# A change to a kernel

A Trainium2 kernel in Tile for eight cores. Each change is traced through the code before it is run; then its result is given, and at the end why.

## The inputs

From the reference program:

~~~python
kernel_name = 'mk_xattn_seq_d1_seqx_r2_6139e0'
~~~

The reference program's inputs, by name, type and shape, before any split over the cores:

~~~text
x: bfloat16 [4, 1024, 512]
ctx_1024: bfloat16 [4, 1024, 512]
L0_xattn_qkv_w: bfloat16 [1536, 512]
L0_xattn_sa_out_w: bfloat16 [512, 512]
L0_xattn_sa_out_b: bfloat16 [512]
L0_xattn_r_w1: bfloat16 [128, 512]
L0_xattn_r_b1: bfloat16 [128]
L0_xattn_r_w2: bfloat16 [1, 128]
L0_xattn_r_b2: bfloat16 [1]
L0_xattn_ca_in_w: bfloat16 [1536, 512]
L0_xattn_ca_in_b: bfloat16 [1536]
L0_xattn_ca_out_w: bfloat16 [512, 512]
L0_xattn_ca_out_b: bfloat16 [512]
L0_xattn_ff_w1: bfloat16 [2048, 512]
L0_xattn_ff_b1: bfloat16 [2048]
L0_xattn_ff_w2: bfloat16 [512, 2048]
L0_xattn_ff_b2: bfloat16 [512]
L0_xattn_n1_g: bfloat16 [512]
L0_xattn_n1_b: bfloat16 [512]
L0_xattn_n2_g: bfloat16 [512]
L0_xattn_n2_b: bfloat16 [512]
L0_xattn_n3_g: bfloat16 [512]
L0_xattn_n3_b: bfloat16 [512]
~~~

## The kernel

This version passes the check below.

~~~python
from contextlib import ExitStack
import concourse.bass as bass
import concourse.tile as tile
from concourse import mybir
from concourse.kernels.custom_comms.mesh import tile_mesh_allgather_device
F32 = mybir.dt.float32
BF = mybir.dt.bfloat16
ACTF = mybir.ActivationFunctionType
ALU = mybir.AluOpType
ENG = mybir.EngineType
EPS = 1e-5
P = "L0_xattn_"
def input_shard_spec():
    return {"ctx_1024": (("core_a", "core_b"), None, None)}
PACK2 = [("r_b1", 1), ("r_w2", 1), ("n2_g", 4), ("n2_b", 4), ("n3_g", 4), ("n3_b", 4), ("ca_in_b", 12),
         ("ff_b1", 16)]
COL = 0.513e-3
def step(pe=0.0, post=(), deps=(), sets=None, mm=0, sc=0, pts=0, free=False):
    return dict(pe=pe, post=post, deps=deps, sets=sets, mm=mm, sc=sc, pts=pts, free=free)
class Sched:
    PTS = 9
    def __init__(self, t0):
        self.eng = {k: t0 for k in "TADP"}
        self.done = {}
        self.mm = [t0, t0]
        self.sc = [t0, t0, t0]
        self.live = 0
        self.tasks = []
    def add(self, gen, prio):
        self.tasks.append([gen, prio, next(gen), 0.0])
    def start(self, task):
        d = task[2]
        if any(k not in self.done for k in d["deps"]) or (d["pts"] and self.live + d["pts"] > self.PTS):
            return None
        r = max([self.done[k] for k in d["deps"]] + [0.0 if d["free"] else task[3]]) + 0.15
        if d["mm"]:
            r = max(r, self.mm[-2] + 0.1)
        if d["sc"]:
            r = max(r, self.sc[-3] + 0.1, self.sc[-2] - 0.2 if d["sc"] == 2 else 0.0)
        if d["pe"]:
            return max(r, self.eng["T"])
        return max([r] + [self.eng[c[0][0]] for c in d["post"] if c[0][0] != "*"])
    def emit(self, task, t):
        d = task[2]
        end = t + d["pe"]
        if d["pe"]:
            self.eng["T"] = end
        choice = 0
        fin = end
        rel = end
        for chain in d["post"]:
            u = end + 0.1
            for k, (e, dur) in enumerate(chain):
                if e == "*":
                    fd, fa = max(u, self.eng["D"]) + dur[0], max(u, self.eng["A"]) + dur[1]
                    choice = 0 if fd <= fa else 1
                    e, u = ("D", fd) if choice == 0 else ("A", fa)
                else:
                    u = max(u, self.eng[e]) + dur
                self.eng[e] = u
                if d["sc"] == 2 and e == "A":
                    self.sc += [u - dur / 2, u]
                if k == 0:
                    rel = max(rel, u)
                u += 0.1
            fin = max(fin, u)
        if d["mm"]:
            self.mm.append(rel)
        if d["sc"] == 1:
            self.sc.append(rel)
        self.live += d["pts"]
        task[3] = fin
        if d["sets"] is not None:
            self.done[d["sets"]] = fin
        try:
            task[2] = task[0].send(choice)
        except StopIteration:
            self.tasks.remove(task)
    def run(self):
        while self.tasks:
            now = self.eng["T"]
            best = None
            for task in self.tasks:
                t = self.start(task)
                if t is None:
                    continue
                key = (max(t, now + 0.05), task[1])
                if best is None or key < best[0]:
                    best = (key, task, t)
            assert best is not None, "schedule is stuck"
            self.emit(best[1], best[2])
def kernel(tc, ins, outs):
    nc = tc.nc
    out = outs[0]
    x = ins["x"]
    ctx = ins["ctx_1024"]
    W = {k[len(P):]: v for k, v in ins.items() if k.startswith(P)}
    pid = nc.partition_id()
    bidx = pid // 2
    h = pid % 2
    with ExitStack() as es:
        cp = es.enter_context(tc.tile_pool(name="cp", bufs=1))
        wk = es.enter_context(tc.tile_pool(name="wk", bufs=3))
        scp = es.enter_context(tc.tile_pool(name="scp", bufs=3, space=bass.MemoryType.PSUM))
        mmp = es.enter_context(tc.tile_pool(name="mmp", bufs=2, space=bass.MemoryType.PSUM))
        def sc_tile(dt=F32):
            return scp.tile([128, 1024 if dt == F32 else 2048], dt, tag="sc", name="sc")
        def mm_tile(dt=F32):
            return mmp.tile([128, 512 if dt == F32 else 1024], dt, tag="mm", name="mm")
        es.enter_context(tc.manual_schedule(engines={ENG.PE, ENG.Activation, ENG.SP, ENG.DVE, ENG.Pool}))
        xall = wk.tile([128, 4, 2, 512], BF, name="xall", tag="big8", bufs=2)
        xv = x.rearrange("b (s j p) d -> b j p s d", j=2, p=128)
        clk = [2.2]
        F = Sched(1.0)
        def arrive(key, us):
            clk[0] += us + 0.2
            F.done[key] = clk[0] + 1.8
        def load_x(s0, s1):
            for s in range(s0, s1):
                arrive(("x", s), 0.75)
            for j, hh in ((0, h), (1, 1 - h)):
                nc.sync.dma_start(out=xall[:, s0:s1, j, :],
                                  in_=xv[bass.ds(bidx, 1), bass.ds(hh, 1)][0, 0][:, s0:s1, :])
        def wT(name, rows, r0=0, tname=None):
            src = W[name]
            t = cp.tile([128, src.shape[1] // 128, rows], BF, name=tname or name)
            nc.sync.dma_start_transpose(out=t[:], in_=src[r0:r0 + rows, :])
            arrive(tname or name, 1.8 * rows * src.shape[1] / (512 * 512))
            return t
        def load_rows(eng, names, tname):
            t = cp.tile([64, 128], BF, name=tname)
            o = 0
            for name, n in names:
                src = W[name] if name != "r_w2" else W[name][0]
                eng.dma_start(out=t[o:o + n, :], in_=src.rearrange("(c p) -> c p", p=128))
                col[name] = (o, n)
                o += n
            return t, o
        load_x(0, 1)
        col = {}
        o = 0
        for name, n in PACK2:
            col[name] = (o, n)
            o += n
        pro1, np1 = load_rows(nc.scalar, [("n1_g", 4), ("n1_b", 4)], "pro1")
        def brow(name, lo, n):
            t = cp.tile([128, n], BF, name=name + "_b%d" % lo)
            nc.gpsimd.dma_start(out=t[:], in_=W[name][lo:lo + n].partition_broadcast(128))
            return t
        pro2, np2 = load_rows(nc.scalar, PACK2, "pro2")
        rb2b = cp.tile([128, 1], BF, name="rb2b")
        nc.scalar.dma_start(out=rb2b[:], in_=W["r_b2"][0:1].partition_broadcast(128))
        F.done["par2"] = 11.0
        wkT = wT("qkv_w", 512, 512, "wkT")
        wqT = wT("qkv_w", 512, 0, "wqT")
        load_x(1, 2)
        wvT = wT("qkv_w", 512, 1024, "wvT")
        x0 = wk.tile([128, 8, 512], BF, name="x0", tag="big8", bufs=2)
        x0v = x[0].rearrange("(t p) d -> p t d", p=128)
        for q in range(2):
            nc.sync.dma_start(out=x0[:, 4 * q:4 * q + 4, :], in_=x0v[:, 4 * q:4 * q + 4, :])
            arrive(("x0", q), 1.6)
        load_x(2, 4)
        rw1T = wT("r_w1", 128)
        ctxT = cp.tile([128, 4, 1024], BF, name="ctxT")
        nc.sync.dma_start_transpose(out=ctxT[:], in_=ctx[0])
        arrive("ctx", 3.6)
        cvT = wT("ca_in_w", 512, 1024, "cvT")
        soT = wT("sa_out_w", 512)
        coT = wT("ca_out_w", 512)
        ckT = wT("ca_in_w", 512, 512, "ckT")
        cqT = wT("ca_in_w", 512, 0, "cqT")
        f1T = wT("ff_w1", 2048)
        f2T = wT("ff_w2", 512)
        ones = cp.tile([128, 512], BF, name="ones")
        nc.vector.memset(ones[:], 1.0)
        mhalf = cp.tile([128, 8], F32, name="mhalf")
        nc.vector.memset(mhalf[:], -0.5)
        hc = cp.tile([128, 2], F32, name="hc")
        nc.vector.memset(hc[:, 0:1], 0.0)
        nc.vector.memset(hc[:, 1:2], 1.0)
        ident = cp.tile([128, 128], BF, name="ident")
        nc.gpsimd.affine_select(out=ident[:], in_=ones[:, 0:128], pattern=[[1, 128]], compare_op=ALU.is_equal,
                                fill=0.0, base=0, channel_multiplier=-1)
        msk = cp.tile([128, 2, 128], BF, name="msk")
        nc.gpsimd.affine_select(out=msk[:, 0, :], in_=ones[:, 0:128], pattern=[[1, 128]], compare_op=ALU.is_ge,
                                fill=0.0, base=0, channel_multiplier=-1)
        ii = cp.tile([128, 4], F32, name="ii")
        nc.gpsimd.iota(ii[:], pattern=[[256, 4]], base=1, channel_multiplier=1, allow_small_or_imprecise_dtypes=True)
        hcol = cp.tile([128, 1], F32, name="hcol")
        nc.vector.tensor_copy(out=hcol[:], in_=hc[:, bass.ds(h, 1)])
        nc.vector.tensor_scalar(out=msk[:, 1, :], in0=ones[:, 0:128], scalar1=hcol[:], scalar2=None, op0=ALU.mult)
        rowinv = cp.tile([128, 4], F32, name="rowinv")
        nc.vector.scalar_tensor_tensor(out=rowinv[:], in0=hcol[:].to_broadcast([128, 4]), scalar=128.0, in1=ii[:],
                                       op0=ALU.mult, op1=ALU.add)
        nc.vector.reciprocal(out=rowinv[:], in_=rowinv[:])
        warm = sc_tile()
        for i in range(18):
            nc.tensor.matmul(warm[:, 0:512], lhsT=ones[:, 0:128], rhs=ones[:], start=True, stop=True)
        par = cp.tile([128, 64], F32, name="par")
        def params(pro, n, o):
            pp = mm_tile(BF)
            nc.tensor.transpose(pp[:, 0:n], pro[0:n, :], ident[0:n, 0:n])
            nc.vector.tensor_copy(out=par[:, o:o + n], in_=pp[:, 0:n])
        def pc(name, base=8):
            return par[:, base + col[name][0]:base + col[name][0] + col[name][1]]
        g1, b1n, rb1, rw2 = pc("n1_g", 0), pc("n1_b", 0), pc("r_b1"), pc("r_w2")
        g2, b2n, g3, b3n = pc("n2_g"), pc("n2_b"), pc("n3_g"), pc("n3_b")
        cibf, fb1 = pc("ca_in_b"), pc("ff_b1")
        def ln_stats(srcs, name):
            n = len(srcs)
            st = wk.tile([128, n, 6], F32, name="st" + name, tag="st%d" % n)
            mv = wk.tile([128, n, 2], F32, name="mv" + name, tag="mv%d" % n)
            for i, s in enumerate(srcs):
                nc.vector.bn_stats(out=st[:, i, :], in_=s)
            for i in range(n):
                nc.vector.bn_aggr(out=mv[:, i, :], in_=st[:, i, :])
            ve = wk.tile([128, n], F32, name="ve" + name, tag="ve%d" % n)
            nc.vector.tensor_scalar(out=ve[:], in0=mv[:, :, 1], scalar1=EPS, scalar2=None, op0=ALU.add)
            rs = wk.tile([128, n], F32, name="rs" + name, tag="rs%d" % n)
            nc.gpsimd.tensor_tensor(out=rs[:], in0=ve[:], in1=mhalf[:, 0:n], op=ALU.pow)
            return mv, rs
        def normalize(dst, src, mv, rs, i):
            nc.vector.tensor_scalar(out=dst, in0=src, scalar1=mv[:, i, 0:1], scalar2=rs[:, i:i + 1],
                                    op0=ALU.subtract, op1=ALU.mult)
        KT = cp.tile([128, 4, 8, 128], BF, name="KT")
        QT = cp.tile([128, 4, 4, 128], BF, name="QT")
        Va = cp.tile([128, 8, 16, 33], BF, name="Va")
        VM = cp.tile([128, 8, 528], BF, name="VM")
        KcT = cp.tile([128, 4, 1024], BF, name="KcT")
        QcT = cp.tile([128, 4, 4, 128], BF, name="QcT")
        Vc = cp.tile([128, 8, 16, 33], BF, name="Vc")
        res = cp.tile([128, 4, 512], F32, name="res")
        denall = cp.tile([128, 2, 4, 16], F32, name="denall")
        nc.gpsimd.memset(Va[:, :, :, 32:33], 1.0)
        def evac(eng, dst, src):
            if eng == 0:
                nc.vector.tensor_copy(out=dst, in_=src)
            else:
                nc.scalar.copy(out=dst, in_=src)
        xns = {}
        def g_ln1(s):
            yield step(post=[[("D", 1.6), ("P", 0.67)]], deps=[("x", s)])
            mv, rs = ln_stats([xall[:, s, j, :] for j in range(2)], "l1%d" % s)
            yield step(post=[[("D", 0.65)]], sets=("xn", s))
            if s % 2 == 0:
                xns[s // 2] = wk.tile([128, 2, 2, 512], BF, name="xn", tag="w4", bufs=2)
            xn = xns[s // 2]
            for j in range(2):
                normalize(xn[:, s % 2, j, :], xall[:, s, j, :], mv, rs, j)
        rst = {}
        def g_rstats():
            st = cp.tile([128, 4, 6], F32, name="rst")
            mv0 = cp.tile([128, 8, 2], F32, name="mv0")
            sq = cp.tile([128, 2, 4], F32, name="rsq")
            for i in range(4):
                yield step(post=[[("A", 1.25)]], deps=[("x0", 0)], sets=("rsA", i))
                junk = wk.tile([128, 512], BF, name="junk", tag="a1", bufs=5)
                nc.scalar.activation(out=junk[:], in_=x0[:, i, :], func=ACTF.Copy, accum_out=sq[:, 0, i:i + 1])
                junk2 = wk.tile([128, 512], BF, name="junk", tag="a1", bufs=5)
                nc.scalar.activation(out=junk2[:], in_=x0[:, i, :], func=ACTF.Square, accum_out=sq[:, 1, i:i + 1])
                yield step(post=[[("D", 0.75)]], deps=[("x0", 1)], free=True, sets=("rsD", i))
                nc.vector.bn_stats(out=st[:, i, :], in_=x0[:, 4 + i, :])
                nc.vector.bn_aggr(out=mv0[:, 4 + i, :], in_=st[:, i, :])
            yield step(post=[[("D", 0.9), ("P", 1.65)]], deps=[("rsA", 3)])
            nc.vector.tensor_scalar(out=sq[:], in0=sq[:], scalar1=1.0 / 512, scalar2=None, op0=ALU.mult)
            nc.vector.tensor_copy(out=mv0[:, 0:4, 0], in_=sq[:, 0, :])
            m2 = cp.tile([128, 4], F32, name="m2")
            nc.vector.tensor_tensor(out=m2[:], in0=sq[:, 0, :], in1=sq[:, 0, :], op=ALU.mult)
            nc.vector.tensor_tensor(out=mv0[:, 0:4, 1], in0=sq[:, 1, :], in1=m2[:], op=ALU.subtract)
            ve = cp.tile([128, 8], F32, name="ve0")
            nc.vector.tensor_scalar(out=ve[:], in0=mv0[:, :, 1], scalar1=EPS, scalar2=None, op0=ALU.add)
            rs0 = cp.tile([128, 8], F32, name="rs0")
            nc.gpsimd.tensor_tensor(out=rs0[:], in0=ve[:], in1=mhalf[:], op=ALU.pow)
            rst["mv"], rst["rs"] = mv0, rs0
        def g_proj(s):
            yield step(pe=0.6, post=[[("D", 0.64)], [("A", 0.9)]], deps=[("xn", s), "par1"], mm=1, sets=("xT", s))
            xn = xns[s // 2][:, s % 2]
            xT = wk.tile([128, 4, 2, 128], BF, name="xT", tag="xT", bufs=2)
            pt = mm_tile(BF)
            for dc in range(4):
                for j in range(2):
                    nc.tensor.transpose(pt[:, (dc * 2 + j) * 128:(dc * 2 + j + 1) * 128],
                                        xn[:, j, dc * 128:(dc + 1) * 128], ident[:])
            for dc in range(4):
                src = pt[:, dc * 256:(dc + 1) * 256].rearrange("p (a b) -> p a b", a=2)
                if dc % 2:
                    nc.scalar.activation(out=xT[:, dc], in_=src, func=ACTF.Identity, scale=g1[:, dc:dc + 1],
                                         bias=b1n[:, dc:dc + 1])
                else:
                    nc.vector.tensor_scalar(out=xT[:, dc], in0=src, scalar1=g1[:, dc:dc + 1],
                                            scalar2=b1n[:, dc:dc + 1], op0=ALU.mult, op1=ALU.add)
            xT_ = [("xT", s)]
            for op in range(2):
                e = yield step(pe=2048 * COL, post=[[("*", (0.6, 0.48))]], deps=xT_ + ["wkT"], mm=1, sets=("K", s, op),
                               free=True)
                ps = mm_tile()
                for o2 in range(2):
                    oc = 2 * op + o2
                    for dc in range(4):
                        nc.tensor.matmul(ps[:, o2 * 256:o2 * 256 + 256], lhsT=wkT[:, dc, oc * 128:(oc + 1) * 128],
                                         rhs=xT[:, dc], start=dc == 0, stop=dc == 3)
                dst = KT[:, 2 * op:2 * op + 2, 2 * s:2 * s + 2, :].rearrange("p a b c -> p a (b c)")
                evac(e, dst, ps[:, 0:512].rearrange("p (a b) -> p a b", a=2))
            e = yield step(pe=2048 * COL, post=[[("*", (0.6, 0.48))]], deps=xT_ + ["wqT"], mm=1, sets=("Q", s), free=True)
            ps = mm_tile()
            for oc in range(4):
                for dc in range(4):
                    nc.tensor.matmul(ps[:, oc * 128:oc * 128 + 128], lhsT=wqT[:, dc, oc * 128:(oc + 1) * 128],
                                     rhs=xT[:, dc, 0, :], start=dc == 0, stop=dc == 3)
            evac(e, QT[:, :, s, :], ps[:, 0:512].rearrange("p (a b) -> p a b", a=4))
            for j in range(2):
                e = yield step(pe=2048 * COL, post=[[("*", (0.6, 0.48))]], deps=xT_ + ["wvT"], mm=1, sets=("V", s, j),
                               free=True)
                pos = 2 * s + j
                ps = mm_tile()
                for dc in range(4):
                    nc.tensor.matmul(ps[:, 0:512], lhsT=xT[:, dc, j, :], rhs=wvT[:, dc, :], start=dc == 0, stop=dc == 3)
                evac(e, Va[:, pos, :, 0:32], ps[:, 0:512].rearrange("p (a b) -> p a b", a=16))
        kpos = cp.tile([128, 4, 2], F32, name="kpos")
        nkeep = cp.tile([128, 4], F32, name="nkeep")
        usc = cp.tile([128, 4], F32, name="usc")
        def hilo(src, n, name):
            t = cp.tile([128, n, 2, 16], BF, name="hl" + name)
            l = cp.tile([128, n, 16], F32, name="hll" + name)
            nc.vector.tensor_copy(out=t[:, :, 0, :], in_=src)
            nc.vector.tensor_tensor(out=l[:], in0=src, in1=t[:, :, 0, :], op=ALU.subtract)
            nc.vector.tensor_copy(out=t[:, :, 1, :], in_=l[:])
            return t
        def g_router():
            yield from g_rstats()
            yield step(pe=1.0, post=[[("D", 2.2)]], deps=["par2"], mm=1)
            mv0, rs0 = rst["mv"], rst["rs"]
            rb2 = cp.tile([128, 1], F32, name="rb2")
            nc.vector.tensor_copy(out=rb2[:], in_=rb2b[:])
            rw = cp.tile([128, 2, 8], F32, name="rw")
            nc.vector.tensor_scalar(out=rw[:, 0, :], in0=rs0[:], scalar1=1.0 / 64, scalar2=None, op0=ALU.mult)
            nc.vector.scalar_tensor_tensor(out=rw[:, 1, :], in0=rw[:, 0, :], scalar=-1.0, in1=mv0[:, :, 0],
                                           op0=ALU.mult, op1=ALU.mult)
            wts = cp.tile([128, 2, 8, 4], BF, name="wts")
            nc.vector.memset(wts[:], 0.0)
            hi = cp.tile([128, 2, 8], BF, name="hi")
            lo = cp.tile([128, 2, 8], F32, name="lo")
            nc.vector.tensor_copy(out=hi[:], in_=rw[:])
            nc.vector.tensor_tensor(out=lo[:], in0=rw[:], in1=hi[:], op=ALU.subtract)
            for b in range(2):
                pr = slice(64 * b, 64 * b + 64)
                nc.vector.tensor_copy(out=wts[pr, :, :, b], in_=hi[pr])
                nc.vector.tensor_copy(out=wts[pr, :, :, 2 + b], in_=lo[pr])
            ps = mm_tile()
            v = ps[:, 0:128].rearrange("p (c t k) -> p c t k", c=4, t=8)
            first = True
            for dc in range(4):
                for t in range(8):
                    nc.tensor.matmul(v[:, dc, t, :], lhsT=x0[:, t, dc * 128:(dc + 1) * 128], rhs=wts[:, 0, t, :],
                                     start=first, stop=False, skip_group_check=True)
                    first = False
                nc.tensor.matmul(ps[:, dc * 32:dc * 32 + 32], lhsT=ones[:, 0:128],
                                 rhs=wts[:, 1].rearrange("p a b -> p (a b)"),
                                 start=False, stop=True, skip_group_check=True)
            xb = cp.tile([128, 4, 8, 4], F32, name="xb")
            nc.vector.tensor_copy(out=xb[:].rearrange("p a b c -> p (a b c)"), in_=ps[:, 0:128])
            xbs = cp.tile([128, 4, 8, 2], F32, name="xbs")
            nc.vector.tensor_tensor(out=xbs[:], in0=xb[:, :, :, 0:2], in1=xb[:, :, :, 2:4], op=ALU.add)
            xbf = xbs[:].rearrange("p a b c -> p a (b c)")
            nc.vector.tensor_tensor(out=xbf, in0=xbf, in1=g1.unsqueeze(2).to_broadcast([128, 4, 16]), op=ALU.mult)
            nc.vector.tensor_tensor(out=xbf, in0=xbf, in1=b1n.unsqueeze(2).to_broadcast([128, 4, 16]), op=ALU.add)
            xbh = hilo(xbf, 4, "x")
            yield step(pe=0.6, post=[[("D", 1.4)]], deps=["r_w1"], mm=1)
            ps = mm_tile()
            for oc in range(4):
                for dc in range(4):
                    nc.tensor.matmul(ps[:, oc * 32:oc * 32 + 32], lhsT=wkT[:, dc, oc * 128:(oc + 1) * 128],
                                     rhs=xbh[:, dc, :, :], start=dc == 0, stop=dc == 3)
            brs = cp.tile([128, 4, 2, 16], F32, name="brs")
            nc.vector.tensor_copy(out=brs[:].rearrange("p a b c -> p (a b c)"), in_=ps[:, 0:128])
            br = cp.tile([128, 4, 16], F32, name="br")
            nc.vector.tensor_tensor(out=br[:], in0=brs[:, :, 0, :], in1=brs[:, :, 1, :], op=ALU.add)
            brh = hilo(br[:], 4, "b")
            yield step(pe=0.6, post=[[("D", 1.4)]], deps=["r_w1"], mm=1)
            ps = mm_tile()
            for oc in range(4):
                nc.tensor.matmul(ps[:, 0:32], lhsT=rw1T[:, oc, :], rhs=brh[:, oc, :, :], start=oc == 0, stop=oc == 3)
            hds = cp.tile([128, 32], F32, name="hds")
            nc.vector.tensor_copy(out=hds[:], in_=ps[:, 0:32])
            hd = cp.tile([128, 1, 16], F32, name="hd")
            nc.vector.tensor_tensor(out=hd[:, 0, :], in0=hds[:, 0:16], in1=hds[:, 16:32], op=ALU.add)
            nc.vector.tensor_scalar(out=hd[:, 0, :], in0=hd[:, 0, :], scalar1=rb1, scalar2=0.0, op0=ALU.add, op1=ALU.max)
            nc.vector.tensor_scalar(out=hd[:, 0, :], in0=hd[:, 0, :], scalar1=rw2, scalar2=None, op0=ALU.mult)
            hdh = hilo(hd[:], 1, "h")
            yield step(pe=0.6, post=[[("D", 3.0)]], mm=1, sets="keep")
            ps = mm_tile()
            nc.tensor.matmul(ps[:, 0:32], lhsT=ones[:, 0:128], rhs=hdh[:, 0, :, :], start=True, stop=True)
            rsb = cp.tile([128, 32], F32, name="rsb")
            nc.vector.tensor_copy(out=rsb[:], in_=ps[:, 0:32])
            rr = cp.tile([128, 16], F32, name="rr")
            nc.vector.scalar_tensor_tensor(out=rr[:], in0=rsb[:, 0:16], scalar=rb2[:], in1=rsb[:, 16:32],
                                           op0=ALU.add, op1=ALU.add)
            nc.vector.tensor_scalar(out=rr[:], in0=rr[:], scalar1=0.0, scalar2=None, op0=ALU.is_gt)
            kt = cp.tile([128, 4, 2], F32, name="kt")
            for b in range(2):
                pr = slice(64 * b, 64 * b + 64)
                nc.vector.tensor_copy(out=kt[pr].rearrange("p a b -> p (a b)"),
                                      in_=rr[pr, :].rearrange("p (t b) -> p t b", b=2)[:, :, b])
            kd = cp.tile([128, 4], F32, name="kd")
            nc.vector.tensor_tensor(out=kd[:], in0=kt[:, :, 1], in1=kt[:, :, 0], op=ALU.subtract)
            nc.vector.tensor_scalar(out=kd[:], in0=kd[:], scalar1=hcol[:], scalar2=None, op0=ALU.mult)
            nc.vector.tensor_tensor(out=kpos[:, :, 0], in0=kt[:, :, 0], in1=kd[:], op=ALU.add)
            nc.vector.tensor_tensor(out=kpos[:, :, 1], in0=kt[:, :, 1], in1=kd[:], op=ALU.subtract)
            nc.vector.tensor_scalar(out=nkeep[:], in0=kpos[:, :, 0], scalar1=-1.0, scalar2=1.0, op0=ALU.mult, op1=ALU.add)
            nc.vector.tensor_tensor(out=usc[:], in0=nkeep[:], in1=rowinv[:], op=ALU.mult)
        VS = cp.tile([128, 3, 16, 32], BF, name="VS")
        VMh = {}
        def mask_V(s):
            for j in range(2):
                pos = 2 * s + j
                nc.vector.tensor_scalar(out=VM[:, pos, :], in0=Va[:, pos].rearrange("p a b -> p (a b)"),
                                        scalar1=kpos[:, s, j:j + 1], scalar2=None, op0=ALU.mult)
            t = wk.tile([128, 528], BF, name="VMh", tag="VMh", bufs=2)
            nc.vector.tensor_scalar(out=t[:], in0=VM[:, 2 * s + 1, :], scalar1=hcol[:], scalar2=None, op0=ALU.mult)
            VMh[s] = t
            nc.gpsimd.tensor_tensor(out=res[:, s, :], in0=xall[:, s, 0, :], in1=sob[:], op=ALU.add)
            if s < 3:
                nc.gpsimd.tensor_tensor(out=VS[:, s], in0=Va[:, 2 * s, :, 0:32], in1=Va[:, 2 * s + 1, :, 0:32], op=ALU.add)
                if s:
                    nc.gpsimd.tensor_tensor(out=VS[:, s], in0=VS[:, s], in1=VS[:, s - 1], op=ALU.add)
        def g_U(s):
            yield step(post=[[("D", 0.85)], [("P", 3.4)]], deps=["keep", ("V", s, 0), ("V", s, 1)], sets=("M", s))
            mask_V(s)
            yield step(pe=1536 * COL, post=[[("D", 0.66)]], mm=1, sets=("U", s))
            ps = mm_tile()
            nc.tensor.matmul(ps[:], lhsT=msk[:, 0, :], rhs=Va[:, 2 * s, :, 0:32], start=True, stop=False)
            if s:
                nc.tensor.matmul(ps[:], lhsT=ones[:, 0:128], rhs=VS[:, s - 1], start=False, stop=False)
            nc.tensor.matmul(ps[:], lhsT=msk[:, 1, :], rhs=Va[:, 2 * s + 1, :, 0:32], start=False, stop=True)
            U = wk.tile([128, 512], BF, name="U", tag="U", bufs=2)
            U_t[s] = U
            nc.vector.tensor_scalar(out=U[:], in0=ps[:], scalar1=usc[:, s:s + 1], scalar2=None, op0=ALU.mult)
        def g_crossK(oc):
            for half in range(2):
                e = yield step(pe=2048 * COL, post=[[("*", (0.66, 0.57))]], deps=["ctx", "ckT", "par2"], mm=1,
                               sets=("Kc", oc, half), free=True)
                ps = mm_tile()
                for dc in range(4):
                    nc.tensor.matmul(ps[:], lhsT=ckT[:, dc, oc * 128:(oc + 1) * 128],
                                     rhs=ctxT[:, dc, 512 * half:512 * half + 512], start=dc == 0, stop=dc == 3)
                dst, bk = KcT[:, oc, 512 * half:512 * half + 512], cibf[:, 4 + oc:5 + oc]
                if e:
                    nc.scalar.activation(out=dst, in_=ps[:], func=ACTF.Identity, bias=bk)
                else:
                    nc.vector.tensor_scalar(out=dst, in0=ps[:], scalar1=bk, scalar2=None, op0=ALU.add)
        cobv = cp.tile([128, 512], F32, name="cobv")
        def g_crossV():
            for k in range(8):
                e = yield step(pe=2048 * COL, post=[[("*", (0.6, 0.48))]], deps=["ctx", "cvT", "vone"], mm=1, sets=("Vc", k),
                               free=True)
                ps = mm_tile()
                for dc in range(4):
                    nc.tensor.matmul(ps[:], lhsT=ctxT[:, dc, k * 128:(k + 1) * 128], rhs=cvT[:, dc, :],
                                     start=dc == 0, stop=dc == 3)
                evac(e, Vc[:, k, :, 0:32], ps[:].rearrange("p (a b) -> p a b", a=16))
        def g_cobv():
            yield step(post=[[("D", 0.6)]], deps=["par2"])
            bvc = cp.tile([128, 4, 128], BF, name="bvc")
            nc.vector.tensor_copy(out=bvc[:], in_=cibf[:, 8:12].unsqueeze(2).to_broadcast([128, 4, 128]))
            yield step(pe=2048 * COL, post=[[("D", 0.6)]], deps=["ca_out_w"], mm=1, sets="cobv")
            ps = mm_tile()
            for t in range(4):
                nc.tensor.matmul(ps[:], lhsT=bvc[:, t, :], rhs=coT[:, t, :], start=t == 0, stop=t == 3)
            nc.vector.tensor_tensor(out=cobv[:], in0=ps[:], in1=cob[:], op=ALU.add)
        def batch(phase, s, t, poss):
            tiles = [sc_tile(), sc_tile()]
            dbl = phase == 0 and s == 0
            n = 4 if dbl else len(poss)
            for tt in range(2 if dbl else 1):
                for jj, pos in enumerate(poss):
                    for i in range(4):
                        pr = slice(32 * i, 32 * i + 32)
                        lhsT = KT[pr, t + tt, pos, :] if phase == 0 else KcT[pr, t, pos * 128:(pos + 1) * 128]
                        q = (QT if phase == 0 else QcT)[pr, t + tt, s, :]
                        o = (i % 2) * 512 + (2 * tt + jj) * 128
                        nc.tensor.matmul(tiles[i // 2][:, o:o + 128], lhsT=lhsT, rhs=q, start=True, stop=True,
                                         tile_position=(32 * i, 0), skip_group_check=True)
            sc = 512.0 ** -0.5 if phase == 0 else 32.0 ** -0.5
            pts = []
            for i in range(2):
                pt = wk.tile([128, 2, 4, 128], BF, name="pt", tag="pt", bufs=9)
                nc.scalar.activation(out=pt[:, :, 0:n, :].rearrange("p a b c -> p a (b c)"),
                                     in_=tiles[i][:].rearrange("p (a b) -> p a b", a=2)[:, :, 0:n * 128],
                                     func=ACTF.Exp, scale=sc)
                if phase == 0 and poss[-1] == 2 * s + 1:
                    for k in (0, 2) if dbl else (n - 2,):
                        w = pt[:, :, k, :]
                        nc.gpsimd.affine_select(out=w, in_=w, pattern=[[0, 2], [1, 128]], compare_op=ALU.is_ge,
                                                fill=0.0, base=0, channel_multiplier=-1)
                pts.append(pt)
            return poss, pts
        attn_t = {}
        U_t = {}
        def pv(phase, s, t, batches):
            off = 2 * (t % 2) if phase == 0 and s == 0 else 0
            accT = mm_tile()
            acc = accT[:, 0:132].rearrange("p (b c) -> p b c", b=4)
            first = True
            n = sum(len(b[0]) for b in batches)
            for i in range(4):
                k = 0
                for poss, pts in batches:
                    for jj, pos in enumerate(poss):
                        hd_ = 4 * t + i
                        if phase:
                            rhs = Vc[:, pos, hd_, :]
                        elif pos == 2 * s + 1:
                            rhs = VMh[s][:, hd_ * 33:hd_ * 33 + 33]
                        else:
                            rhs = VM[:, pos, hd_ * 33:hd_ * 33 + 33]
                        k += 1
                        nc.tensor.matmul(acc[:, i, :], lhsT=pts[i // 2][:, i % 2, jj + off, :], rhs=rhs,
                                         start=first, stop=k == n, skip_group_check=True)
                        first = False
            if (phase, s) not in attn_t:
                attn_t[phase, s] = wk.tile([128, 512], BF, name="attn", tag="a1", bufs=5)
            attn = attn_t[phase, s]
            den = denall[:, phase, s, 4 * t:4 * t + 4]
            rec = wk.tile([128, 4], F32, name="rec", tag="rec")
            av = attn[:, 128 * t:128 * t + 128].rearrange("p (a b) -> p a b", a=4)
            rb = rec[:].unsqueeze(2).to_broadcast([128, 4, 32])
            if phase == 0:
                nc.vector.tensor_scalar(out=den, in0=acc[:, :, 32], scalar1=nkeep[:, s:s + 1], scalar2=None, op0=ALU.add)
                nc.vector.reciprocal(out=rec[:], in_=den)
                nc.vector.tensor_scalar(out=rec[:], in0=rec[:], scalar1=kpos[:, s, 0:1], scalar2=None, op0=ALU.mult)
                tmp = wk.tile([128, 4, 32], F32, name="tmpa", tag="tmpa")
                nc.vector.tensor_tensor(out=tmp[:], in0=acc[:, :, 0:32], in1=rb, op=ALU.mult)
                nc.gpsimd.tensor_tensor(out=av, in0=tmp[:],
                                        in1=U_t[s][:, 128 * t:128 * t + 128].rearrange("p (a b) -> p a b", a=4), op=ALU.add)
            else:
                nc.vector.tensor_copy(out=den, in_=acc[:, :, 32])
                nc.vector.reciprocal(out=rec[:], in_=den)
                nc.vector.tensor_tensor(out=av, in0=acc[:, :, 0:32], in1=rb, op=ALU.mult)
        def transp4(src, eng, g=None, b=None):
            pt = mm_tile(BF)
            for dc in range(4):
                nc.tensor.transpose(pt[:, dc * 128:dc * 128 + 128], src[:, dc * 128:dc * 128 + 128], ident[:])
            o = wk.tile([128, 4, 128], BF, name="tr", tag="tr", bufs=3)
            if g is None:
                evac(eng, o[:].rearrange("p a b -> p (a b)"), pt[:, 0:512])
            else:
                for dc in range(4):
                    if eng:
                        nc.scalar.activation(out=o[:, dc, :], in_=pt[:, dc * 128:dc * 128 + 128], func=ACTF.Identity,
                                             scale=g[:, dc:dc + 1], bias=b[:, dc:dc + 1])
                    else:
                        nc.vector.tensor_scalar(out=o[:, dc, :], in0=pt[:, dc * 128:dc * 128 + 128],
                                                scalar1=g[:, dc:dc + 1], scalar2=b[:, dc:dc + 1], op0=ALU.mult,
                                                op1=ALU.add)
            return o
        def proj_res(phase, s, aT, w):
            ps = mm_tile()
            for t in range(4):
                nc.tensor.matmul(ps[:], lhsT=aT[:, t, :], rhs=w[:, t, :], start=t == 0, stop=t == 3)
            nc.vector.tensor_tensor(out=res[:, s, :], in0=ps[:], in1=res[:, s, :], op=ALU.add)
        def ln_a(s, name):
            return ln_stats([res[:, s, :]], name)
        def ln_b(s, mvrs, bias):
            y = wk.tile([128, 512], BF, name="y", tag="a1", bufs=5)
            normalize(y[:], res[:, s, :], mvrs[0], mvrs[1], 0)
            nc.gpsimd.tensor_tensor(out=res[:, s, :], in0=res[:, s, :], in1=bias[:], op=ALU.add)
            return y
        def g_head(phase, s, w, bias, g, b):
            e = yield step(pe=0.3, post=[[("*", (0.33, 0.48))]], deps=[("att", phase, s)], mm=1)
            aT = transp4(attn_t[phase, s], e)
            yield step(pe=2048 * COL, post=[[("D", 1.75), ("P", 0.55)]], mm=1,
                       deps=["sa_out_w" if phase == 0 else "ca_out_w"])
            proj_res(phase, s, aT, w)
            mvrs = ln_a(s, "l%d" % (2 + phase))
            yield step(post=[[("D", 0.46)], [("P", 1.1)]], deps=["cobv"])
            y = ln_b(s, mvrs, bias)
            e = yield step(pe=0.3, post=[[("*", (1.0, 0.9))]], mm=1)
            return transp4(y, e, g, b)
        def g_chain0(s):
            yT = yield from g_head(0, s, soT, cobv, g2, b2n)
            yield step(pe=2048 * COL, post=[[("D", 0.6)]], mm=1, sets=("Qc", s), deps=["cqT"])
            ps = mm_tile()
            for oc in range(4):
                for dc in range(4):
                    nc.tensor.matmul(ps[:, oc * 128:oc * 128 + 128], lhsT=cqT[:, dc, oc * 128:(oc + 1) * 128],
                                     rhs=yT[:, dc, :], start=dc == 0, stop=dc == 3)
            nc.vector.tensor_tensor(out=QcT[:, :, s, :], in0=ps[:].rearrange("p (a b) -> p a b", a=4),
                                    in1=cibf[:, 0:4].unsqueeze(2).to_broadcast([128, 4, 128]), op=ALU.add)
        ov = out.rearrange("b (s j p) d -> b s p j d", j=2, p=128)
        def g_chain1(s, last):
            yT = yield from g_head(1, s, coT, fb2, g3, b3n)
            hT = None
            hsets = []
            for fq in range(4):
                both = last
                post = [[("D", 0.55)], [("A", 0.55)]] if both else [[("*", (1.03, 1.0))]]
                e = yield step(pe=2048 * COL, post=post, mm=1, deps=["ff_w1"] + ([("yT", s)] if fq else []), free=fq > 0,
                               sets=("h", s, fq))
                if fq == 0:
                    F.done["yT", s] = 0.0
                    hT = wk.tile([128, 16, 128], BF, name="hT", tag="w4", bufs=2)
                ps = mm_tile()
                for f in range(4):
                    fc = 4 * fq + f
                    for dc in range(4):
                        nc.tensor.matmul(ps[:, f * 128:f * 128 + 128], lhsT=f1T[:, dc, fc * 128:(fc + 1) * 128],
                                         rhs=yT[:, dc, :], start=dc == 0, stop=dc == 3)
                for f in range(4):
                    fc = 4 * fq + f
                    if (both and f % 2) or (not both and e):
                        nc.scalar.activation(out=hT[:, fc, :], in_=ps[:, f * 128:f * 128 + 128], func=ACTF.Relu,
                                             bias=fb1[:, fc:fc + 1])
                    else:
                        nc.vector.tensor_scalar(out=hT[:, fc, :], in0=ps[:, f * 128:f * 128 + 128],
                                                scalar1=fb1[:, fc:fc + 1], scalar2=0.0, op0=ALU.add, op1=ALU.max)
                hsets.append(("h", s, fq))
            for lo, hi in ((0, 8), (8, 16)) if not last else ((0, 16),):
                yield step(pe=(hi - lo) * 512 * COL, post=[[("D", 0.6)]], mm=1, deps=hsets + ["ff_w2"])
                ps = mm_tile()
                for fc in range(lo, hi):
                    nc.tensor.matmul(ps[:], lhsT=hT[:, fc, :], rhs=f2T[:, fc, :], start=fc == lo, stop=fc == hi - 1)
                if hi < 16:
                    nc.vector.tensor_tensor(out=res[:, s, :], in0=ps[:], in1=res[:, s, :], op=ALU.add)
            ofin = wk.tile([128, 512], BF, name="ofin", tag="a1", bufs=5)
            nc.vector.tensor_tensor(out=ofin[:], in0=ps[:], in1=res[:, s, :], op=ALU.add)
            every = wk.tile([128, 8, 512], BF, name="every", tag="big8", bufs=2)
            tile_mesh_allgather_device(tc, every[:], ofin[:], "R p f -> S p R f", replica_groups=[list(range(8))])
            for b in range(4):
                nc.sync.dma_start(out=ov[b, s], in_=every[:, 2 * b:2 * b + 2, :])
        groups = [(ph, s, t) for ph in range(2) for s in range(4) for t in range(4)]
        bmap = {}
        def chunks_of(phase, s):
            poss = list(range(2 * s + 2)) if phase == 0 else list(range(8))
            return [poss[i:i + 4] for i in range(0, len(poss), 4)]
        def g_scores():
            for phase, s, t in groups:
                if phase == 0 and s == 0 and t % 2:
                    bmap[phase, s, t] = bmap[phase, s, t - 1]
                    F.done["E", phase, s, t] = F.done["E", phase, s, t - 1]
                    continue
                bmap[phase, s, t] = []
                ch = chunks_of(phase, s)
                for ci, poss in enumerate(ch):
                    if phase == 0:
                        deps = [("K", s, 0), ("K", s, 1), ("Q", s)] if t % 2 == 0 or s else []
                    else:
                        deps = [("Qc", s), ("Kc", t, 0), ("Kc", t, 1)]
                    n = 4 if s == 0 and phase == 0 else len(poss)
                    diag = phase == 0 and ci == len(ch) - 1
                    exp = 2 * (0.05 + n * 0.214)
                    post = [[("A", exp), ("P", 1.45 if s == 0 else 0.75)]] if diag else [[("A", exp)]]
                    yield step(pe=0.22 + 0.066 * n, post=post, deps=deps, sc=2, pts=2, free=True,
                               sets=("E", phase, s, t) if ci == len(ch) - 1 else None)
                    bmap[phase, s, t].append(batch(phase, s, t, poss))
        def g_pv():
            for phase, s, t in groups:
                n = sum(len(c) for c in chunks_of(phase, s))
                deps = [("E", phase, s, t)] + ([("M", s), ("U", s)] if phase == 0 else [("Vc", k) for k in range(8)])
                post = [[("D", 0.85)] + ([("P", 0.4)] if phase == 0 else [])]
                yield step(pe=4 * n * 0.0255 + 0.05, post=post, deps=deps, mm=1, free=True, sets=("pv", phase, s, t))
                pv(phase, s, t, bmap[phase, s, t])
                if not (phase == 0 and s == 0 and t % 2 == 0):
                    F.live -= 2 * len(bmap[phase, s, t])
                if t == 3:
                    F.done["att", phase, s] = max(F.done.get(("pv", phase, s, k), 0.0) for k in range(4))
                    F.add(g_chain0(s) if phase == 0 else g_chain1(s, s == 3), 2 + 0.1 * s if phase == 0 else 4 + 0.1 * s)
        def g_late():
            yield step(post=[[("P", 0.57)]], deps=[("M", 0)], sets="vone")
            nc.gpsimd.memset(Vc[:, :, :, 32:33], 1.0)
        def g_par1():
            yield step(pe=0.1, post=[[("D", 0.1)]], deps=[("x", 0)], mm=1, sets="par1")
            params(pro1, np1, 0)
        def g_par2():
            yield step(pe=0.1, post=[[("D", 0.12)]], deps=[("xT", 0)], mm=1, sets="par2")
            params(pro2, np2, 8)
        del F.done["par2"]
        F.eng["T"] = 6.0
        F.add(g_par1(), 0.5)
        F.add(g_par2(), 2)
        F.add(g_pv(), 0)
        F.add(g_scores(), 1)
        for s in range(4):
            F.add(g_ln1(s), 1.5 + 0.1 * s)
            F.add(g_proj(s), 5 + s)
            F.add(g_U(s), 3 + 0.1 * s)
        F.add(g_router(), 3.5)
        F.add(g_late(), 9)
        F.add(g_cobv(), 9)
        F.add(g_crossV(), 10)
        for oc in range(4):
            F.add(g_crossK(oc), 11 + oc)
        sob = brow("sa_out_b", 0, 512)
        cob = brow("ca_out_b", 0, 512)
        fb2 = brow("ff_b2", 0, 512)
        F.run()
~~~

## The check

Each version is built for the chip and then run in the instruction-level simulator with its race detector on. The run must end, and the outputs must be finite and agree with the reference within bounds. A version can fail by a data race, a semaphore race, a deadlock, NaN or inf, wrong values, a read of memory that it has not written, or a refusal by the build. The simulator fills memory that was never written with NaN and refuses most reads of bytes that still belong to an earlier tile. Tile gives a tile its slot at its first write; tiles of one tag take their slots in the order in which the code first writes them, while other ready work may be reordered; a deadlock over slots is found when the kernel is built. The race detector takes semaphore waits and drains, with what follows from them, as order. Queue order serves between TensorE's matmuls and transposes, except in the row-tile case below; on another engine it does not order a compute instruction's write after an earlier compute instruction's read, whatever the distance. It also counts as data races, when nothing orders them, two engines on one PSUM bank and 32-partition quadrant, reads included; two matmuls from different row tiles of one tiling mode into one bank and quadrant; and two Pool instructions in which different Q7 cores both read or both write the same 16 partitions, the cores being counted from each operand's start partition. A wait on an engine's compute instruction covers its earlier compute instructions. Most reads of SBUF or PSUM bytes last written under another tensor's name are refused, padding included.

## Change 1, to the kernel above

~~~diff
--- before.py
+++ after.py
@@ -84,7 +84,7 @@
                 t = self.start(task)
                 if t is None:
                     continue
-                key = (max(t, now + 0.05), task[1])
+                key = (max(t, now + 0.3) if task[2]["pe"] else max(t - 1.2, now + 0.3), task[1])
                 if best is None or key < best[0]:
                     best = (key, task, t)
             assert best is not None, "schedule is stuck"
@@ -694,3 +694,4 @@
         cob = brow("ca_out_b", 0, 512)
         fb2 = brow("ff_b2", 0, 512)
         F.run()
+        print('PRED', F.eng)
~~~

### Trace

1. Hunk 1 alters only the sort key in `Sched.run`. PE steps get `max(t, now + 0.3)`; steps without PE work get `max(t - 1.2, now + 0.3)`. No tile, bank or shape changes, but the code order on every engine can, and so can first writes under tags `VMh`, `U`, `mm`, `pt`, `a1`, `tr`, `w4`, `mv2`. Hunk 2 prints a dictionary of floats at build time.

2. Is hunk 2 legal? `F.eng` exists and the print emits no instruction. Harmless.

3. Can a consumer now be emitted before its producer? `start` returns None while `any(k not in self.done for k in d["deps"])`, and `done` entries for tiles appear only in `emit`. `params`, `mask_V`, `cobv`, `vone` and U stay behind their keys. `xns[s // 2]` has no key for odd s: `g_ln1(3)` needs `g_ln1(2)`'s second step. x2 arrives at 16.45 and x3 at 17.4, D and P are monotone, and the lower s has the lower priority number, so the second steps keep their order. No unwritten read here.

4. Slots of `mv2`/`rs2` (3 bufs): x arrivals are about 4.95, 9.9, 16.45, 17.4. Steps 1 of s=2 and s=3 may both precede step 2 of s=2, but s=0 and s=1 are finished by then. Two are live, three fit.

5. `mm` and `sc` tiles are allocated and evacuated inside one step. `pt` stays guarded by `self.live + d["pts"] > self.PTS`. `a1` holds about one tile per live chain plus the current `attn`; five suffice.

6. `VMh` has `bufs=2` and no counter. `mask_V(s)` is a non-PE step writing it on DVE; `pv(0, s, t)` reads it through `rhs = VMh[s][...]` for t=0..3. So `VMh` of s=2 needs all four `pv(0,0,t)` matmul groups finished. Only timing in the key keeps `mask_V(2)` late, and the key just moved it 1.2 earlier. Can it overtake?

7. Let K be the modelled finish of "keep". M0: t=K+0.15, D to K+1.1, P to K+3.65, done K+3.75. M1: t=K+3.65, key K+2.45, so it is emitted before U0; P becomes K+7.15. U0 cannot start before K+3.9, because its `task[3]` includes the Pool chain.

8. PE fillers are available then: the late `g_proj(3)` steps and crossK (ckT arrives near 29.85, K being around 33), each 2048*COL = 1.05. They push U0's start to S between K+3.9 and K+4.65. U0 takes 0.79 on PE and 0.66 on D; done is S+1.65, so pv000 has t of at least S+1.8. After U0 the PE stands at S+0.79, where one more filler wins on now+0.3; T becomes S+1.84. Then pv000 (priority 0) ties with M2 and goes first. P becomes K+7.55.

9. Next choice: pv001 has t = `self.mm[-2] + 0.1`, the filler's release plus 0.1, about S+2.54. M2 (its V(2) steps plausibly emitted near 27 to 30) has key max(K+6.35, S+2.39). For S above about K+3.81 M2 is smaller. Other mm users share pv001's bound, and the scores are blocked with 8 pts live until pv001. So M2 goes before pv001. Under the old key M2 stood at K+7.55, behind it.

10. What follows on the engines? DVE reaches the write of `VMh` for s=2 and waits for pv001, pv002 and pv003 matmuls. pv001 and pv002 take the two `mm` slots; both evacuations (`nc.vector.tensor_scalar(out=den, in0=acc...`) lie behind the `VMh` write on DVE. `tc.manual_schedule` lists PE and DVE, so each keeps the written order, and an instruction that waits there holds up all that is written after it on its engine. pv003 waits for an `mm` slot: a cycle between PE and DVE.

11. Correction on certainty: without fillers at that moment, S=K+3.9 and pv000 is at K+5.7, pv001 at K+6.25 against M2 at K+6.35. pv001 then frees 2 pts, a score batch pushes P by 0.75, and M2 falls behind pv003. The margin is 0.1 to 0.25, and K's exact place among the fillers is only estimated.

12. Does the same danger recur at M3? E(0,1,2) and E(0,1,3) end on P, which M2 delays; M3's t equals P, so its key is P-1.2, before pv012 and pv013. That survives only if no DVE-evacuated mm tile, such as U2's, comes between. A second exposure.

13. Data races and PSUM conflicts: Tile derives the semaphores from accesses, and row tiles in `batch` keep their `tiles[i // 2]` halves (`o = (i % 2) * 512`), unchanged. Beyond the keys, values rest on the order of `mask_V(s)`, which reads `VS[:, s - 1]`, and on that of `xns` in step 3; modelled time and the lower priority number of the lower s keep both.

14. Weighing: no value or race fault is found; the exposed point is the two-slot `VMh` ring overtaken by `mask_V(2)`. The forecast is a slot deadlock found at the build, likely rather than certain because the schedule was estimated.

Verdict before the run: it deadlocks (chance of passing: 37 in 100).

### Result

The version deadlocked.

~~~text
concourse.bass_interp.DeadlockException: Deadlock detected!
Tile VMh_850 (needed by I-851, InstTensorScalarPtr from kernel.py::420) is waiting for a slot of tag 'VMh' (without tag= or offset=, a tile's tag is its name) of pool 'wk' (bufs=2); all of that tag's slots are held by VMh_773, VMh_809.
Tile mm_911 (needed by I-912, InstMatmult from kernel.py::518) is waiting for a slot of tag 'mm' (without tag= or offset=, a tile's tag is its name) of pool 'mmp' (bufs=2); all of that tag's slots are held by mm_855, mm_871.
If the tiles on a line above must be live at the same time, raise bufs= for their tag or give some of them another tag.
Core 0, ins I-865, InstTensorScalarPtr from kernel.py::529 deadlocked waiting for instruction I-851, InstTensorScalarPtr from kernel.py::420 to start in instruction I-865
Core 0, ins I-866, InstReciprocal from kernel.py::530 deadlocked waiting for instruction I-865, InstTensorScalarPtr from kernel.py::529 to complete in instruction I-866
Core 0, ins I-867, InstTensorScalarPtr from kernel.py::531 deadlocked waiting for instruction I-866, InstReciprocal from kernel.py::530 to complete in instruction I-867
Core 0, ins I-869, InstTensorTensor from kernel.py::533 deadlocked waiting for instruction I-867, InstTensorScalarPtr from kernel.py::531 to complete in instruction I-869
Core 0, ins I-869, InstTensorTensor from kernel.py::533 deadlocked waiting for instruction I-865, InstTensorScalarPtr from kernel.py::529 to start in instruction I-869
Core 0, ins I-870, InstTensorTensor from kernel.py::534 deadlocked waiting for instruction I-869, InstTensorTensor from kernel.py::533 to complete in instruction I-870
Core 0, ins I-881, InstTensorScalarPtr from kernel.py::529 deadlocked waiting for instruction I-869, InstTensorTensor from kernel.py::533 to start in instruction I-881
Core 0, ins I-882, InstReciprocal from kernel.py::530 deadlocked waiting for instruction I-881, InstTensorScalarPtr from kernel.py::529 to complete in instruction I-882
[cut]
~~~

## Trying a fix

Steps 9 and 10 found this: VMh_850 (I-851) precedes the pv evacuations I-865 and I-881, whose mm_855 and mm_871 block mm_911. `mask_V(s)` must follow `pv(0, s - 2, 3)`; that key also protects the two-slot tag U, which a larger VMh ring would not.

~~~diff
--- before.py
+++ after.py
@@ -426,5 +426,7 @@
                     nc.gpsimd.tensor_tensor(out=VS[:, s], in0=VS[:, s], in1=VS[:, s - 1], op=ALU.add)
         def g_U(s):
-            yield step(post=[[("D", 0.85)], [("P", 3.4)]], deps=["keep", ("V", s, 0), ("V", s, 1)], sets=("M", s))
+            yield step(post=[[("D", 0.85)], [("P", 3.4)]],
+                       deps=["keep", ("V", s, 0), ("V", s, 1)] + ([("pv", 0, s - 2, 3)] if s > 1 else []),
+                       sets=("M", s))
             mask_V(s)
             yield step(pe=1536 * COL, post=[[("D", 0.66)]], mm=1, sets=("U", s))
~~~

`g_pv` emits its groups in order, so the key `("pv", 0, s - 2, 3)` puts every reader of the old `VMh` and `U` before their reuse. No dependency cycle arises, since that group needs only `M` and `U` of s - 2, and no memory is added. The sort key stays as changed. The remaining risk is another ring, such as `a1`, `tr` or `w4`, overtaken later in the reordered schedule, which the build stopped too early to show. Chance of passing: 84 in 100.

The patched version passed the check.

The patched version passed, on the simulator and not on a chip. The patch cures the slot cycle for the check and leaves the sort key as changed. It gives up part of the early start: from s=2, all of `mask_V(s)` waits for `pv(0, s - 2, 3)`, though only `VMh` reuses a slot. A larger `VMh` ring is another place, untried, which would leave `U` without a key. The forecast's "needs only `M` and `U` of s - 2" is false: `g_pv` also needs `("E", phase, s, t)`.

## Why change 1 failed

The code order put I-851, the third `VMh` write, ahead of the evacuations I-865 and I-881 on DVE. I-851 waits for a slot that is held until the matmuls of `pv003` have read it, those matmuls wait for mm_911, and mm_911 needs a slot that only these evacuations free. Before the change only modelled time protected the two-slot `VMh` ring, since `max(t, now + 0.05)` placed `mask_V(2)` no earlier than its modelled start. The term `max(t - 1.2, now + 0.3)` took that away, and no key stood in its place.

On a chip. The build stops while the instructions are being ordered, so no program exists and nothing reaches a chip.

The trace in hindsight. Steps 6 to 10 decided it: the predicted order, with `mask_V(2)` ahead of `pv001`, `pv002` and `pv003`, fits the message. Two statements are too broad, without effect on the forecast. Step 3 says that `done` entries for tiles appear only in `emit`, but `arrive` sets those of loaded tiles, and `g_scores`, `g_pv` and `g_chain1` set "E", "att" and "yT" themselves. Step 8's K+7.55 for P holds only for S up to K+4.01; above that `pv000` leaves P at S+3.54, and the key of M2 is still max(K+6.35, S+2.39).

Recounted: x arrivals 4.95, 9.9, 16.45, 17.4; `ckT` at 29.85; U0 done at S+1.65; `pv000` ends at S+2.09, hence S+2.39; K+6.35 against S+2.54 gives K+3.81.

Step 11's doubt is settled in favour of the early `mask_V(2)`. K near 33, the V(2) times and the exact fillers were guesses, and the message does not identify the fillers. Step 5's "five suffice" was not counted, though the patched version met no deadlock at that ring.

Step 12's exposure at M3 never showed, because the first build stopped earlier. The patched version closes it with `("pv", 0, 1, 3)`, the key that `g_U(3)` now waits for.

To carry over. When a change moves steps earlier in a hand-built emission order, check every tile ring for something that keeps the writer that reuses a slot behind the last reader of the old tile: a dependency key, a counter such as `live` for `pt`, or use inside one step as for `mm`. A ring kept safe only by modelled time, here two `VMh` slots, can close a cycle with a two-slot PSUM ring evacuated on the same engine.
